# A change to a kernel

A Trainium2 kernel in raw Bass. Each change is traced through the code before it is run; then its result is given, and at the end why.

## The inputs

The reference program's inputs, by name, type and shape:

~~~text
x: float32 [16, 128, 256]
ctx_2048: float32 [16, 128, 256]
g_xattn: float32 [2]
g_ffn: float32 [2]
L0_xattn_Wq: float32 [256, 256]
L0_xattn_bq: float32 [256]
L0_xattn_Wkv: float32 [256, 512]
L0_xattn_bkv: float32 [512]
L0_xattn_Wp: float32 [256, 256]
L0_xattn_bp: float32 [256]
L0_ffn_w_norm: float32 [256]
L0_ffn_w_router: float32 [256, 32]
L0_ffn_w_gate: float32 [32, 256, 176]
L0_ffn_w_up: float32 [32, 256, 176]
L0_ffn_w_down: float32 [32, 176, 256]
L0_ffn_sw_gate: float32 [256, 704]
L0_ffn_sw_up: float32 [256, 704]
L0_ffn_sw_down: float32 [704, 256]
L0_ffn_w_shared_gate: float32 [256, 1]
L1_xattn_time_decay: float32 [256]
L1_xattn_time_first: float32 [256]
L1_ffn_gate_w: float32 [256, 8]
L1_ffn_w_gate: float32 [8, 256, 176]
L1_ffn_w_up: float32 [8, 256, 176]
L1_ffn_w_down: float32 [8, 176, 256]
L1_ffn_sw_gate: float32 [256, 352]
L1_ffn_sw_up: float32 [256, 352]
L1_ffn_sw_down: float32 [352, 256]
~~~

## The kernel

This version passes the check below. Parts that the changes do not touch are left out, as marked.

~~~python
from contextlib import ExitStack, contextmanager
import numpy as np
import concourse.bass as bass
from concourse import mybir
ALU = mybir.AluOpType
ACT = mybir.ActivationFunctionType
AX = mybir.AxisListType
F32 = mybir.dt.float32
BF16 = mybir.dt.bfloat16
F16 = mybir.dt.float16
U8 = mybir.dt.uint8
U16 = mybir.dt.uint16
U32 = mybir.dt.uint32
ds = bass.ds
P = 128
ROUND = 12582912.0
LN_EPS = 1e-5
RMS_EPS = 1e-6
FAR = float(1 << 20)
class Mark:
    def __init__(self, name, rel, loop):
        self.name, self.rel, self.loop = name, rel, loop
class Loop:
    def __init__(self, number, i, n, per, start):
        self.number, self.i, self.n, self.per, self.start, self.open = number, i, n, per, start, True
class Ledger:
    HEAD_START = 1024
    def __init__(self, nc, ctx):
        self.nc = nc
        self.engines = {"pe": nc.tensor, "dve": nc.vector, "act": nc.scalar, "pool": nc.gpsimd, "sp": nc.sync}
        self.sem = {n: ctx.enter_context(nc.semaphore(f"finished_{n}")) for n in ("pe", "dve", "act", "pool")}
        self.count = {n: self.HEAD_START for n in self.sem}
        self.loop = None
        self.loops = 0
        self.seen = {}
        for n in self.sem:
            self.engines[n].sem_inc(self.sem[n], self.HEAD_START)
    def done(self, name, instruction):
        self.count[name] += 1
        instruction.then_inc(self.sem[name], 1)
        return Mark(name, self.count[name], self.loop)
    def wait(self, waiter, marks, back=0):
# ... lines 43 to 49 left out
        for m in best.values():
# ... lines 51 to 62 left out
            else:
# ... lines 64 to 66 left out
                self.seen[key] = m.rel - back * lp.per[m.name]
            self.engines[waiter].wait_ge(self.sem[m.name], value)
    def run(self, name, after, build):
        self.wait(name, after)
        return self.done(name, build(self.engines[name]))
    @contextmanager
    def repeat(self, n, **per):
        per = {e: per.get(e, 0) for e in self.sem}
        start = dict(self.count)
        with self.nc.Fori(0, n) as i:
            self.loops += 1
            self.loop = Loop(self.loops, i, n, per, start)
            self.count = {e: 0 for e in self.sem}
            yield i
            assert self.count == per, f"counts in one iteration: {self.count}"
        self.loop.open = False
        self.loop = None
        self.count = {e: start[e] + n * per[e] for e in self.sem}
    def meet(self):
        marks = [Mark(n, self.count[n], None) for n in self.sem]
        for waiter in self.engines:
            self.wait(waiter, marks)
def program(nc, a, out, stop=None):
    x, ctx_in = a["x"], a["ctx_2048"]
    B, T, C = x.shape
    NT = B
    NTOK = NT * T
    H = 16
    HD = C // H
    CK = C // P
    NPAIR = H // 2
    KB = 64
    E0, K0, F0 = a["L0_ffn_w_gate"].shape[0], 4, a["L0_ffn_w_gate"].shape[2]
    CAP = 128
# ... lines 101 to 103 left out
    FC = F0 // 2
    G = 4
    NG = NT // G
    assert T == P and F0 == F1 and CK == 2 and NTOK == 2048
    dispatched = nc.dram_tensor("dispatched_rows", [E0 * CAP, C], F32).ap()
    answered = nc.dram_tensor("answered_rows", [E0 * CAP, C], F32).ap()
    NBLOCKS1 = -(-(NTOK * K1 // P + E1) // 8) * 8
    dispatched1 = nc.dram_tensor("dispatched_rows_1", [NBLOCKS1 * P, C], F32).ap()
    answered1 = nc.dram_tensor("answered_rows_1", [NBLOCKS1 * P, C], F32).ap()
    ZEROED = (E0 * CAP + NBLOCKS1 * P) // 512
    with ExitStack() as whole:
        led = Ledger(nc, whole)
        def sem(name):
            return whole.enter_context(nc.semaphore(name))
        def dve(after, build):
            return led.run("dve", after, build)
        def act(after, build):
            return led.run("act", after, build)
        def pool(after, build):
            return led.run("pool", after, build)
        def buffers(stack):
            return lambda name, shape, dt=F32: stack.enter_context(nc.sbuf_tensor(name, shape, dt))
        sb = buffers(whole)
        bank = whole.enter_context(nc.psum_tensor("bank", [P, 8, 512], F32))
        def flat(b0, b1):
            return bank[:, b0:b1, :].rearrange("p b n -> p (b n)")
        def matmuls(after, groups):
            led.wait("pe", after)
            for dst, terms in groups:
                for n, (lhsT, rhs) in enumerate(terms):
                    mm = nc.tensor.matmul(dst, lhsT, rhs, start=(n == 0), stop=(n == len(terms) - 1))
            return led.done("pe", mm)
        def transposes(after, pairs, ident):
            led.wait("pe", after)
            for dst, src in pairs:
                mm = nc.tensor.transpose(dst, src, ident)
            return led.done("pe", mm)
        def previous_iteration(waiter, *names):
            for n in names:
                led.wait(waiter, [Mark(n, led.loop.per[n], led.loop)], back=1)
# ... lines 144 to 164 left out
        with ExitStack() as attention:
# ... lines 166 to 173 left out
            with ExitStack() as prepare:
# ... lines 175 to 189 left out
                def fetch_tokens(g):
                    nc.sync.dma_start(x_sb[:, g * G:(g + 1) * G, :], xr[:, g * G:(g + 1) * G, :]).then_inc(s_x[g], 16)
                    nc.scalar.dma_start(ctx_sb[:, g * G:(g + 1) * G, :], cr[:, g * G:(g + 1) * G, :]).then_inc(s_ctx[g], 16)
# ... lines 193 to 212 left out
                m_z = pool([], lambda e: e.memset(zeros[:], 0.0))
                led.wait("sp", [m_z])
                for rows in [dispatched[512 * r:512 * (r + 1), :] for r in range(E0 * CAP // 512)] + \
                            [dispatched1[512 * r:512 * (r + 1), :] for r in range(NBLOCKS1 * P // 512)]:
                    nc.sync.dma_start(rows.rearrange("(p f) c -> p (f c)", p=P), zeros[:]).then_inc(s_zero, 16)
                m_eps = dve([], lambda e: e.memset(eps_ln[:], LN_EPS))
                dve([], lambda e: e.memset(eps_rms[:], RMS_EPS))
                def tile_stats(t, ready):
                    return dve(ready, lambda e: e.bn_stats(stats[:, t, :], x_sb[:, t, :]))
                def layer_stats(m, t0=0, t1=NT):
                    led.wait("dve", [m])
                    for t in range(t0, t1):
                        m = dve([], lambda e: e.bn_aggr(mv[:, t, :], stats[:, t, :]))
                    m = act([m, m_eps], lambda e: e.activation(std[:, t0:t1], mv[:, t0:t1, 1], ACT.Sqrt, bias=eps_ln[:], scale=1.0))
                    m = dve([m], lambda e: e.reciprocal(rstd[:, t0:t1], std[:, t0:t1]))
                    return dve([m], lambda e: e.scalar_tensor_tensor(nmr[:, t0:t1], mv[:, t0:t1, 0], -1.0, rstd[:, t0:t1], ALU.mult, ALU.mult))
                def first_stats(t0, t1):
                    for t in range(t0, t1):
                        if t % G == 0:
                            nc.vector.wait_ge(s_x[t // G], 16)
                        m = tile_stats(t, [])
                    return layer_stats(m, t0, t1)
# ... lines 235 to 240 left out
                M = {}
                def turned_in(src, banks, after):
                    return transposes(after, [(flat(*banks)[:, (c * G + k) * P:(c * G + k + 1) * P], src[:, k, c * P:(c + 1) * P])
                                              for c in range(CK) for k in range(G)], ident[:])
                def project(m_in, srcT, w, c0, bias, banks):
                    return matmuls(m_in, [(flat(*banks)[:, k * C:(k + 1) * C],
                                           [(ones_row[:], bias[:])] + [(srcT[:, c, k * P:(k + 1) * P], w[:, c, c0:c0 + C]) for c in range(CK)])
                                          for k in range(G)])
                def inputs(g):
                    led.wait("dve", [M.get(("turn x", g - 1)), first_stats(0, G) if g == 0 else m_stats])
                    for k in range(G):
                        t = g * G + k
                        m = dve([], lambda e: e.tensor_scalar(xn[:, k, :], x_sb[:, t, :], rstd[:, t:t + 1], nmr[:, t:t + 1], ALU.mult, ALU.add))
                    M["turn x", g] = turned_in(xn, (0, 2), [m, M.get(("v out", g - 1))])
                    M["x turned", g] = act([M["turn x", g], M.get(("q product", g - 1))],
                                           lambda e: e.copy(xnT[:].rearrange("p c n -> p (c n)"), flat(0, 2)))
                    nc.tensor.wait_ge(s_ctx[g], 16)
                    m = turned_in(ctx_sb[:, g * G:(g + 1) * G, :], (6, 8), [M.get(("k back", g - 2, 2)), M.get(("k back", g - 2, 3))])
                    M["c turned", g] = act([m], lambda e: e.copy(ctxT[:, :, g * G * P:(g + 1) * G * P], flat(6, 8).rearrange("p (c n) -> p c n", c=CK)))
                def q_products(g):
                    M["q product", g] = project([M["x turned", g], M.get(("q read", g - 1))], xnT, wq, 0, bq_row, (2, 4))
                def k_products(g):
                    cT = ctxT[:, :, g * G * P:(g + 1) * G * P]
                    M["k product", g] = project([M["c turned", g], M.get(("k read", g - 1))], cT, wkv, 0, bk_row, (4, 6))
                def v_products(g):
                    cT = ctxT[:, :, g * G * P:(g + 1) * G * P]
                    m = matmuls([], [(bank[:, c, :], [(wkv[:, k, C + c * P:C + (c + 1) * P], cT[:, k, :]) for k in range(CK)]) for c in range(CK)])
                    for c in range(CK):
                        M["v out", g] = act([m], lambda e: e.activation(vT[:, c, g * G * P:(g + 1) * G * P], bank[:, c, :], ACT.Identity,
                                                                        bias=bv[:, c:c + 1], scale=1.0))
                def value_maxima(g):
                    M["v max", g] = dve([M["v out", g]], lambda e: e.tensor_reduce(vmax[:, :, g], vT[:, :, g * G * P:(g + 1) * G * P], AX.X, ALU.max,
                                                                                   apply_absolute_value=True))
                def quantise(m_in, banks, premult, sc, rc, y):
                    src = flat(*banks).rearrange("p (t h d) -> p (t h) d", t=G, h=H)
                    m = dve([m_in], lambda e: e.tensor_reduce(rc, src, AX.X, ALU.max, apply_absolute_value=True))
                    m_s = dve([m], lambda e: e.tensor_scalar(sc, rc, premult / 127.0, 1e-8, ALU.mult, ALU.max))
                    m = dve([m_s], lambda e: e.reciprocal(rc, sc))
                    if premult != 1.0:
                        m = dve([m], lambda e: e.tensor_scalar(rc, rc, premult, None, ALU.mult))
                    m_y = dve([m], lambda e: e.tensor_tensor(y, src, rc.unsqueeze(2).broadcast_to([P, G * H, HD]), ALU.mult))
                    m = dve([m_y], lambda e: e.tensor_scalar(y, y, 127.0, -127.0, ALU.min, ALU.max))
                    return m_s, m_y, m
                def heads(buffer):
                    return buffer[:].rearrange("p t (h d) -> p (t h) d", h=H)
                def thirds(buffer, r):
                    return buffer[:, :, :, r * HD:(r + 1) * HD].rearrange("p t h d -> p (t h) d")
                def quantise_q(g):
                    sc = sq_all[:, g * G * H:(g + 1) * G * H]
                    m_s, M["q read", g], m = quantise(M["q product", g], (2, 4), 0.25, sc, small[:, 0, :], heads(y1))
                    pool([m_s], lambda e: e.tensor_scalar(nsq_all[:, g * G * H:(g + 1) * G * H], sc, -1.0, None, ALU.mult))
                    m = dve([m, M.get(("q thrice", g - 1))], lambda e: e.tensor_scalar(qint[:], y1[:], ROUND, -ROUND, ALU.add, ALU.add))
                    led.wait("act", [m, M.get(("q back", g - 1, 3))])
                    for r in range(3):
                        M["q thrice", g] = act([], lambda e: e.copy(thirds(qrep, r), heads(qint)))
                def quantise_k(g):
                    sc = small[:, 1, :]
                    _, M["k read", g], m = quantise(M["k product", g], (4, 6), 1.0, sc, small[:, 2, :], heads(y2))
                    m = dve([m], lambda e: e.tensor_scalar(y2[:], y2[:], ROUND, -ROUND, ALU.add, ALU.add))
                    m = dve([m], lambda e: e.tensor_tensor(heads(y2), heads(y2), sc.unsqueeze(2).broadcast_to([P, G * H, HD]), ALU.mult))
                    m = act([m, M.get(("k turn", g - 1, 3))], lambda e: e.copy(thirds(ksplit, 0), heads(y2)))
                    m = dve([m], lambda e: e.tensor_tensor(heads(y2), heads(y2), thirds(ksplit, 0), ALU.subtract))
                    m = act([m], lambda e: e.copy(thirds(ksplit, 1), heads(y2)))
                    M["k split", g] = dve([m], lambda e: e.tensor_tensor(thirds(ksplit, 2), heads(y2), thirds(ksplit, 1), ALU.subtract))
                def turn_back(what, g, m_in, src, put):
                    for k in range(G):
                        view = bank[:, 6 + k % 2, :].bitcast(BF16)
                        m = transposes([m_in, M.get("bank free %d" % (k % 2))],
                                       [(view[:, p * P:(p + 1) * P], src[:, k, 2 * p:2 * p + 2, :].rearrange("p h d -> p (h d)"))
                                        for p in range(NPAIR)], ident_b[:])
                        M[what + " turn", g, k] = m
                        M[what + " back", g, k] = M["bank free %d" % (k % 2)] = put(g, k, m, view.rearrange("p (a n) -> p a n", a=NPAIR))
                def put_q(g, k, m, view):
                    return act([m], lambda e: e.copy(qT_all[:, :, (g * G + k) * P:(g * G + k + 1) * P], view))
                def put_k(g, k, m, view):
                    first = g * G * P + (k // 2) * 2 * P + k % 2
                    return dve([m], lambda e: e.tensor_copy(kT[:, :, first:first + 2 * P - 1:2], view))
                inputs(0)
                m_stats = first_stats(G, NT)
# ... lines 320 to 342 left out
                sv, rv = small[:, 0, 0:CK], small[:, 1, 0:CK]
                m = dve([], lambda e: e.tensor_reduce(sv, vmax[:], AX.X, ALU.max))
                m_sv = dve([m], lambda e: e.tensor_scalar(sv, sv, 1.0 / 127.0, 1e-8, ALU.mult, ALU.max))
                m = dve([m_sv], lambda e: e.reciprocal(rv, sv))
                vint = ctx_sb[:].rearrange("p t c -> p (t c)").bitcast(BF16)[:, 0:CK * NTOK].rearrange("p (c n) -> p c n", c=CK)
                for c in range(CK):
                    mc = dve([m], lambda e: e.tensor_scalar(vT[:, c, :], vT[:, c, :], rv[:, c:c + 1], 127.0, ALU.mult, ALU.min))
                    mc = dve([mc], lambda e: e.tensor_scalar(vT[:, c, :], vT[:, c, :], -127.0, ROUND, ALU.max, ALU.add))
                    mc = dve([mc], lambda e: e.tensor_scalar(vint[:, c, :], vT[:, c, :], -ROUND, None, ALU.add))
                    for b in range(2):
                        view = bank[:, 2 * c + b, :].bitcast(BF16)
                        mt = transposes([mc], [(view[:, k * P:(k + 1) * P], vint[:, c, (8 * b + k) * P:(8 * b + k + 1) * P]) for k in range(8)], ident_b[:])
                        act([mt], lambda e: e.copy(v_sb[:, 8 * b:8 * b + 8, c * P:(c + 1) * P], view.rearrange("p (k n) -> p k n", k=8)))
                    dve([m_sv], lambda e: e.tensor_scalar(wp[:, c, :], wp[:, c, :], sv[:, c:c + 1], None, ALU.mult))
                dve([m_tanh], lambda e: e.tensor_scalar(bp_all[:], bp_all[:], tgates[:, 0:1], None, ALU.mult))
                led.meet()
            attn = sa("attn", [P, NT, C])
            weight8 = sa("weight8", [P, 3, NTOK], U8)
            turned8 = sa("turned8", [P, 3, NTOK // 256, P], U16)
            weight = sa("weight", [P, 3, NTOK // 256, P, 2], BF16)
            NBLOCK = NTOK // 512
            NHEAD = NT * H
            NBLK = NHEAD * NBLOCK
            top = sa("top", [P, NBLK])
            shift = sa("shift", [P, NHEAD])
            bias = sa("bias", [P, NHEAD])
            norm = sa("norm", [P, 2, H, 2])
            rnorm = sa("rnorm", [P, H])
            LN255 = float(np.log(255.0))
            AHEAD, BEHIND = 7, 5
            obank = bank[:, 7, 0:C]
            unit = [flat(3, 5), flat(5, 7)]
            s_blk, s_max = sem("score_blocks_for_maximum"), sem("maxima_taken")
            s_chain, s_bias = sem("bias_steps"), sem("biases_ready")
            s_unit, s_exp = sem("score_units_ready"), sem("exponentials_finished")
            s_turn = [sem(f"weights_turned_{k}") for k in range(3)]
            s_wide, s_val = sem("weights_widened"), sem("head_values_summed")
            s_out, s_ofree, s_rn = sem("tile_outputs_ready"), sem("tile_outputs_taken"), sem("normaliser_steps")
            m_bias = pool([], lambda e: e.tensor_tensor(x_sb[:], x_sb[:], bp_all[:].unsqueeze(1).broadcast_to([P, NT, C]), ALU.add))
            def half(n):
                return slice(KB * (n % 2), KB * (n % 2) + KB)
            def query(n):
                t, h = divmod(n, H)
                return qT_all[half(h), h // 2, t * P:(t + 1) * P]
            def keys(n, first):
                return kT[half(n), (n % H) // 2, first:first + 512]
            def last_reduction(block):
                return 2 * (block // 3) + (1 if block % 3 == 2 else 0)
            NRED = last_reduction(NBLK - 1) + 1
            group_of = [(0, 2), (2, 2)] + [(n, 4) for n in range(4, NHEAD, 4)]
            group_end = {last_reduction(NBLOCK * (n0 + k) - 1): (n0, k, i) for i, (n0, k) in enumerate(group_of)}
            group_index = {n: i for i, (n0, k) in enumerate(group_of) for n in range(n0, n0 + k)}
            tile_end = {last_reduction(NBLOCK * (H * (t + 1) + BEHIND + AHEAD)): t for t in range(NT)}
            def maximum_fills(pe, done, upto):
                while done < min(upto, NBLK):
                    j, k = divmod(done, 3)
                    if j > 0:
                        pe.wait_ge(s_max, 2 * j - 1 if k == 0 else 2 * j)
                    for b in range(done, min(done + (2 if k == 0 else 1), NBLK)):
                        pair, kb, parity = b // (2 * NBLOCK), b % (2 * NBLOCK) // 2, b % 2
                        n = 2 * pair + parity
                        pe.matmul(bank[:, b % 3, :], query(n), keys(n, kb * 512), start=True, stop=True).then_inc(s_blk, 1)
                        done = b + 1
                return done
            def attention_tensor(pe):
                done = maximum_fills(pe, 0, NBLOCK * AHEAD)
                for n in range(NHEAD + BEHIND):
                    for u in range(2):
                        if n < NHEAD:
                            if 2 * n + u >= 2:
                                pe.wait_ge(s_exp, 2 * n + u - 1)
                            for v in range(2):
                                mm = pe.matmul(unit[u][:, v * 512:(v + 1) * 512], query(n), keys(n, u * 1024 + v * 512), start=True, stop=True)
                            mm.then_inc(s_unit, 1)
                        done = maximum_fills(pe, done, NBLOCK * (n + AHEAD) + 2 * (u + 1))
                    m = n - BEHIND
                    if m >= 0:
                        t, h = divmod(m, H)
                        pe.wait_ge(s_wide, m + 1)
                        if h == 0 and t > 0:
                            pe.wait_ge(s_ofree, t)
                        for r in range(NT):
                            mm = pe.matmul(obank[:, h * HD:(h + 1) * HD], weight[:, m % 3, r // 2, :, r % 2], v_sb[:, r, h * HD:(h + 1) * HD],
                                           start=(r == 0), stop=(r == NT - 1))
                        mm.then_inc(s_val, 1)
                        if h == H - 1:
                            pe.wait_ge(s_val, m + 1)
                            pe.nop().then_inc(s_out, 1)
            def attention_vector(ve):
                chain = 0
                for r in range(max(max(tile_end), NRED) + 4):
                    if r < NRED:
                        first = 3 * (r // 2) + 2 * (r % 2)
                        count = min(2 if r % 2 == 0 else 1, NBLK - first)
                        ve.wait_ge(s_blk, first + count)
                        ve.tensor_reduce(top[:, first:first + count], bank[:, first % 3:first % 3 + count, :], AX.X, ALU.max).then_inc(s_max, 1)
                    if r - 1 in group_end:
                        n0, k, i = group_end[r - 1]
                        ve.wait_ge(s_max, r)
                        ve.tensor_reduce(shift[:, n0:n0 + k], top[:, NBLOCK * n0:NBLOCK * (n0 + k)].rearrange("p (a b c) -> p a c b", b=NBLOCK, c=2),
                                         AX.X, ALU.max).then_inc(s_chain, 1)
                    if r - 2 in group_end:
                        n0, k, i = group_end[r - 2]
                        ve.wait_ge(s_chain, 2 * i + 1)
                        ve.tensor_tensor(shift[:, n0:n0 + k], shift[:, n0:n0 + k], nsq_all[:, n0:n0 + k], ALU.mult).then_inc(s_chain, 1)
                    if r - 3 in group_end:
                        n0, k, i = group_end[r - 3]
                        ve.wait_ge(s_chain, 2 * i + 2)
                        ve.tensor_scalar(bias[:, n0:n0 + k], shift[:, n0:n0 + k], LN255, None, ALU.add).then_inc(s_bias, 1)
                    if r in tile_end:
                        t = tile_end[r]
                        ve.wait_ge(s_exp, 2 * H * (t + 1))
                        ve.tensor_tensor(rnorm[:], norm[:, t % 2, :, 0], norm[:, t % 2, :, 1], ALU.add).then_inc(s_rn, 1)
                    if r - 1 in tile_end:
                        ve.wait_ge(s_rn, 2 * tile_end[r - 1] + 1)
                        ve.reciprocal(rnorm[:], rnorm[:]).then_inc(s_rn, 1)
                    if r - 2 in tile_end:
                        t = tile_end[r - 2]
                        ve.wait_ge(s_rn, 2 * t + 2)
                        ve.wait_ge(s_out, t + 1)
                        ve.tensor_tensor(attn[:, t, :].rearrange("p (h d) -> p h d", h=H), obank.rearrange("p (h d) -> p h d", h=H),
                                         rnorm[:].unsqueeze(2).broadcast_to([P, H, HD]), ALU.mult).then_inc(s_ofree, 1)
            def attention_scalar(ac):
                for n in range(NHEAD):
                    t, h = divmod(n, H)
                    ac.wait_ge(s_bias, group_index[n] + 1)
                    if n >= 3:
                        ac.wait_ge(s_turn[n % 3], 16 * (n // 3))
                    if h == 0 and t >= 2:
                        ac.wait_ge(s_ofree, t - 1)
                    for u in range(2):
                        ac.wait_ge(s_unit, 2 * n + u + 1)
                        ac.activation(weight8[:, n % 3, u * 1024:(u + 1) * 1024], unit[u], ACT.Exp, bias=bias[:, n:n + 1],
                                      scale=sq_all[:, n:n + 1], accum_out=norm[:, t % 2, h, u:u + 1]).then_inc(s_exp, 1)
            def attention_sync(sp):
                for n in range(NHEAD):
                    sp.wait_ge(s_exp, 2 * n + 2)
                    if n >= 3:
                        sp.wait_ge(s_wide, n - 2)
                    sp.dma_start_transpose(turned8[:, n % 3, :, :], weight8[:, n % 3, :].bitcast(U16)).then_inc(s_turn[n % 3], 16)
            def attention_pool(po):
                for n in range(NHEAD):
                    po.wait_ge(s_turn[n % 3], 16 * (n // 3 + 1))
                    if n >= 3:
                        po.wait_ge(s_val, n - 2)
                    po.tensor_copy(weight[:, n % 3, :, :, :].rearrange("p c q two -> p (c q two)"),
                                   turned8[:, n % 3, :, :].rearrange("p c q -> p (c q)").bitcast(U8)).then_inc(s_wide, 1)
            attention_tensor(nc.tensor)
            attention_vector(nc.vector)
            attention_scalar(nc.scalar)
            attention_sync(nc.sync)
            attention_pool(nc.gpsimd)
            nc.vector.wait_ge(s_ofree, NT)
            nc.tensor.wait_ge(s_ofree, NT)
            nc.scalar.wait_ge(s_ofree, NT)
            led.meet()
            aT = sa("aT", [P, 2, CK, G * P])
            def turn_attention(g, free):
                m = transposes([free], [(flat(2 * (g % 2), 2 * (g % 2) + 2)[:, (c * G + k) * P:(c * G + k + 1) * P],
                                         attn[:, g * G + k, c * P:(c + 1) * P]) for c in range(CK) for k in range(G)], ident[:])
                return [act([m], lambda e: e.copy(aT[:, g % 2, 0, :], bank[:, 2 * (g % 2), :])),
                        dve([m], lambda e: e.tensor_copy(aT[:, g % 2, 1, :], bank[:, 2 * (g % 2) + 1, :]))]
            added = {}
            turned = {0: turn_attention(0, None)}
            for g in range(NG):
                out_banks = flat(4 + 2 * (g % 2), 6 + 2 * (g % 2))
                if g + 1 < NG:
                    turned[g + 1] = turn_attention(g + 1, product if g else None)
                product = matmuls(turned[g] + [added.get(g - 2)], [(out_banks[:, k * C:(k + 1) * C],
                                                                    [(aT[:, g % 2, c, k * P:(k + 1) * P], wp[:, c, :]) for c in range(CK)])
# ... lines 513 to 518 left out
            led.meet()
        def turn_and_route(make, rows, destT, w=None, n=0, logits=None):
            made = {g: make(g) for g in range(2)}
            read, copied = {}, {}
            for g in range(NG + 1):
                if g < NG:
                    b = 2 * (g % 2)
                    m = transposes([made[g]] + read.get(g - 2, []), [(flat(b, b + 2)[:, (c * G + k) * P:(c * G + k + 1) * P], rows[:, g * G + k, c * P:(c + 1) * P])
                                                                     for c in range(CK) for k in range(G)], ident[:])
                    read[g] = [act([m], lambda e: e.copy(destT[:, 0, g * G * P:(g + 1) * G * P], bank[:, b, :])),
                               dve([m], lambda e: e.tensor_copy(destT[:, 1, g * G * P:(g + 1) * G * P], bank[:, b + 1, :]))]
                    if g + 2 < NG:
                        made[g + 2] = make(g + 2)
                if w is not None and g > 0:
                    r = g - 1
                    m = matmuls(read[r] + [copied.get(r - 2)], [(bank[:, 4 + r % 2, k * n:(k + 1) * n],
# ... lines 535 to 537 left out
        def load(s, dst, src):
            nc.sync.dma_start(dst, src).then_inc(s, 16)
        def silu_times_up(after, rhs, gate_w, up_w, widths, hT, sil, free):
            mh = None
            for c, w in enumerate(widths):
                b = free["n"] % 2
                free["n"] += 1
                mg = matmuls(after + [free["gate", b]], [(bank[0:w, b, :], [(gate_w(c, k), rhs(k)) for k in range(CK)])])
                mu = matmuls([free["up", b]], [(bank[0:w, 2 + b, :], [(up_w(c, k), rhs(k)) for k in range(CK)])])
                ms = act([mg, free["up", b]], lambda e: e.activation(sil[0:w, b, :], bank[0:w, b, :], ACT.Silu))
                mh = dve([ms, mu, free["hidden"]], lambda e: e.tensor_tensor(hT[0:w, c, :], sil[0:w, b, :], bank[0:w, 2 + b, :], ALU.mult))
                free["gate", b], free["up", b] = ms, mh
            return mh
        def nothing_read():
            return {("gate", 0): None, ("gate", 1): None, ("up", 0): None, ("up", 1): None, "hidden": None, "n": 0}
        def top_experts(sr, logits, E, K, tag, ready):
            pr = sr(tag + "pr", [P, NT, E])
            top8, idx8 = sr(tag + "top8", [P, NT, 8]), sr(tag + "idx8", [P, NT, 8], U32)
# ... lines 556 to 575 left out
            return top8, hot, m
        def route(tag, stack, logits, E, K, ready, capacity, dest, wts, owner=None, put=None):
            s = buffers(stack)
            before, every = s(tag + "before", [P, P], BF16), s(tag + "every", [P, P], BF16)
# ... lines 580 to 640 left out
            return m_d
        def dispatch(s_done, dest, K, rows, target, m_d):
            led.wait("pool", [m_d])
            for t in range(NT):
                for k in range(K):
                    nc.gpsimd.indirect_dma_start(out=target, out_offset=bass.IndirectOffsetOnAxis(ap=dest[:, t, k:k + 1], axis=0),
                                                 in_=rows[:, t, :], in_offset=None, bounds_check=target.shape[0] - 1,
                                                 oob_is_err=False).then_inc(s_done, 16)
# ... lines 649 to 663 left out
        def expert_blocks(tag, stack, nblocks, source, target, load_weights, weights):
# ... lines 665 to 671 left out
            for s in range(STORES):
                nc.scalar.nop().then_inc(s_ey[s], 16)
            order = []
            for s in range(TURN + 2):
# ... lines 676 to 687 left out
            with led.repeat(nblocks // TURN, **count) as i:
                m = {}
                def need(waiter, *steps):
                    for step, s in steps:
                        if s >= 0:
                            led.wait(waiter, [m[step, s]])
                        else:
                            engine, rel = place[step, s + TURN]
                            led.wait(waiter, [Mark(engine, rel, led.loop)], back=1)
                def fetch(s):
                    need("sp", ("answer", s - SLOTS))
                    load(s_ew[s % SLOTS], erow[:, s % SLOTS, :], source[ds((i * TURN + s) * P, P), :])
                    return 16 * (1 + load_weights(s % SLOTS, i * TURN + s, s_ew[s % SLOTS]))
                def rows(s):
                    n = fetched.pop(s)
                    nc.tensor.wait_ge(s_ew[s % SLOTS], n)
                    nc.tensor.nop().then_inc(s_ew[s % SLOTS], -n)
                    need("pe", ("rowsT", s - 2))
                    mt = transposes([], [(bank[:, s % 2, c * P:(c + 1) * P], erow[:, s % SLOTS, c * P:(c + 1) * P]) for c in range(CK)], ident[:])
                    need("act", ("hidden", s - 2))
                    m["rowsT", s] = act([mt], lambda e: e.copy(erowT[:, s % 2, :, :].rearrange("p c n -> p (c n)"), bank[:, s % 2, 0:CK * P]))
                def hidden(s):
                    gate_up, _ = weights(s % SLOTS, i * TURN + s)
                    need("pe", ("rowsT", s), ("h", s - 2))
                    m["hidden", s] = matmuls([], [(bank[:, 2 + s % 2, 0:F2], [(erowT[:, s % 2, k, :], gate_up(k)) for k in range(CK)])])
                    need("act", ("hidden", s), ("h", s - 2))
                    m["silu", s] = act([], lambda e: e.activation(esil[:, s % 2, :], bank[:, 2 + s % 2, 0:F0], ACT.Silu))
                    need("dve", ("silu", s), ("turn", s - 2))
                    m["h", s] = dve([], lambda e: e.tensor_tensor(eh[:, s % 2, :], esil[:, s % 2, :], bank[:, 2 + s % 2, F0:F2], ALU.mult))
                def turn(s):
                    need("pe", ("h", s), ("hT", s - 2))
                    m["turn", s] = transposes([], [(bank[0:FC, 4 + s % 2, c * P:(c + 1) * P], eh[:, s % 2, c * FC:(c + 1) * FC]) for c in range(2)], ident[:])
                    need("dve", ("turn", s), ("answer", s - 2))
                    m["hT", s] = dve([], lambda e: e.tensor_copy(ehT[:, s % 2, :, :].rearrange("p c n -> p (c n)"), bank[0:FC, 4 + s % 2, 0:2 * P]))
                def answer(s):
                    _, down = weights(s % SLOTS, i * TURN + s)
                    need("pe", ("hT", s), ("y", s - 2))
                    m["answer", s] = matmuls([], [(bank[:, 6 + s % 2, 0:C], [(ehT[:, s % 2, c, :], down(c)) for c in range(2)])])
                    nc.scalar.wait_ge(s_ey[s % STORES], 16)
                    nc.scalar.nop().then_inc(s_ey[s % STORES], -16)
                    m["y", s] = act([m["answer", s]], lambda e: e.copy(yrow[:, s % STORES, :], bank[:, 6 + s % 2, 0:C]))
                    led.wait("act", [m["y", s]])
                    nc.scalar.dma_start(target[ds((i * TURN + s) * P, P), :], yrow[:, s % STORES, :]).then_inc(s_ey[s % STORES], 16)
# ... lines 731 to 736 left out
        def combine(tag, stack, K, source, dest, wts, acc, tgate, shared, store=None):
# ... lines 738 to 740 left out
            for t in range(NT):
                for k in range(K):
                    nc.gpsimd.indirect_dma_start(out=got[:, t, k, :], out_offset=None, in_=source,
                                                 in_offset=bass.IndirectOffsetOnAxis(ap=dest[:, t, k:k + 1], axis=0),
                                                 bounds_check=source.shape[0] - 1, oob_is_err=False).then_inc(s_got[t], 16)
            def add(first, after=()):
                m = {}
                led.wait("dve", after)
# ... lines 749 to 771 left out
        with ExitStack() as ffn:
# ... lines 773 to 781 left out
            def shared0(i, before_acc=(), between=None):
                return shared_block(i, xT, lambda c, k: swg[:, k, c * P:(c + 1) * P], lambda c, k: swu[:, k, c * P:(c + 1) * P],
                                    lambda c: swd[:, c, :], WID0, hT, sil, acc, sgate, list(before_acc), between)
            with ExitStack() as routing:
# ... lines 786 to 797 left out
                m = [pool([], lambda e: e.memset(swg[:, :, FS0:], 0.0)), pool([], lambda e: e.memset(swu[:, :, FS0:], 0.0)),
                     pool([], lambda e: e.memset(swd[:, NW0 - 1, :], 0.0))]
                led.wait("sp", m)
                load(s_wf, swg[:, :, 0:FS0], a["L0_ffn_sw_gate"].rearrange("(c p) n -> p c n", p=P))
                load(s_wf, swu[:, :, 0:FS0], a["L0_ffn_sw_up"].rearrange("(c p) n -> p c n", p=P))
# ... lines 803 to 814 left out
                def scaled(g):
                    for t in range(g * G, (g + 1) * G):
                        m = dve([], lambda e: e.scalar_tensor_tensor(rows0[:, t, :], acc[:, t, :], rinv[:, t:t + 1], wn[:], ALU.mult, ALU.mult))
                    return m
# ... lines 819 to 839 left out
                def load_expert(s, e, signal):
                    load(signal, wgu[:, s, :, 0, :], a["L0_ffn_w_gate"][e].rearrange("(c p) n -> p c n", p=P))
                    load(signal, wgu[:, s, :, 1, :], a["L0_ffn_w_up"][e].rearrange("(c p) n -> p c n", p=P))
                    load(signal, wdn[:, s, :, :], a["L0_ffn_w_down"][e].rearrange("(c p) n -> p c n", p=FC))
                    return 3
# ... lines 845 to 847 left out
            with ExitStack() as combining:
                last_stats = combine("c0_", combining, K0, answered, dest, wts, acc, tgates[:, 2:3], shared0)
                led.meet()
        def normalised(rows, m_stats):
            led.wait("dve", [m_stats])
            def make(g):
                for t in range(g * G, (g + 1) * G):
                    m = dve([], lambda e: e.tensor_scalar(rows[:, t, :], x_sb[:, t, :], rstd[:, t:t + 1], nmr[:, t:t + 1], ALU.mult, ALU.add))
                return m
            return make
# ... lines 858 to 919 left out
        s_out = sem("output_stored")
        WID1 = [P] * (FS1 // P) + ([FS1 % P] if FS1 % P else [])
        with ExitStack() as ffn1:
# ... lines 923 to 932 left out
            def shared1(i, before_acc=(), between=None):
                return shared_block(i, xT1, lambda c, k: v1g[:, k, c * P:c * P + WID1[c]], lambda c, k: v1u[:, k, c * P:c * P + WID1[c]],
                                    lambda c: v1d[0:WID1[c], c, :], WID1, hT1, sil1, acc1, None, list(before_acc), between)
            with ExitStack() as routing1:
# ... lines 937 to 944 left out
                for e in range(E1):
                    load(s_w1, w1gu[:, e, :, 0:F1], a["L1_ffn_w_gate"][e].rearrange("(c p) n -> p c n", p=P))
                    load(s_w1, w1gu[:, e, :, F1:], a["L1_ffn_w_up"][e].rearrange("(c p) n -> p c n", p=P))
                    load(s_w1, w1d[:, e, :, :], a["L1_ffn_w_down"][e].rearrange("(c p) n -> p c n", p=FC))
                nc.tensor.wait_ge(s_v1, 16 * (3 + len(WID1)))
                m_stats = layer_stats(last_stats)
                turn_and_route(normalised(rows1, m_stats), rows1, xT1, w1r, E1, logits1)
# ... lines 952 to 962 left out
            with ExitStack() as experts1:
                nc.tensor.wait_ge(s_w1, 16 * 3 * E1)
                expert_of = {}
                def weights1(s, block):
                    if s not in expert_of or expert_of[s][0] is not led.loop or expert_of[s][2] == 2:
                        expert_of[s] = [led.loop, nc.tensor.value_load(owner[0:1, ds(block, 1)], min_val=0, max_val=E1 - 1), 0]
                    expert_of[s][2] += 1
                    r = expert_of[s][1]
                    return lambda k: w1gu[:, r, k, :], lambda c: w1d[:, r, c, :]
                expert_blocks("x1_", experts1, NBLOCKS1, dispatched1, answered1, lambda s, block, signal: 0, weights1)
                led.meet()
                def store(t, m):
                    led.wait("sp", [m])
                    nc.sync.dma_start(outr[:, t:t + G, :], x_sb[:, t:t + G, :]).then_inc(s_out, 16)
                combine("c1_", experts1, K1, answered1, dest1, wts1, acc1, tgates[:, 3:4], shared1, store)
                nc.sync.wait_ge(s_out, 16 * NG)
                led.meet()
def kernel(**inputs):
# ... lines 981 to 985 left out
    for name, value in inputs.items():
        arrays[f"in_{name}"] = _np.ascontiguousarray(value)
        args[name] = nc.dram_tensor(f"in_{name}", arrays[f"in_{name}"].shape, mybir.dt.from_np(arrays[f"in_{name}"].dtype),
                                    kind="ExternalInput").ap()
    result = nc.dram_tensor("result", inputs["x"].shape, F32, kind="ExternalOutput").ap()
# ... lines 991 to 993 left out
~~~

## The check

Each version is built for the chip and then run in the instruction-level simulator with its race detector on. The run must end, and the outputs must be finite and agree with the reference within bounds. A version can fail by a data race, a semaphore race, a deadlock, NaN or inf, wrong values, a read of memory that it has not written, or a refusal by the build. The simulator fills memory that was never written with NaN and refuses most reads of bytes that still belong to an earlier tile.

## Change 1, to the kernel above

~~~diff
--- before.py
+++ after.py
@@ -360,108 +360,105 @@
             weight8 = sa("weight8", [P, 3, NTOK], U8)
             turned8 = sa("turned8", [P, 3, NTOK // 256, P], U16)
             weight = sa("weight", [P, 3, NTOK // 256, P, 2], BF16)
+            query2 = sa("query2", [P, 2, H, P], BF16)
             NBLOCK = NTOK // 512
             NHEAD = NT * H
             NBLK = NHEAD * NBLOCK
+            NUNIT = 2 * NHEAD
             top = sa("top", [P, NBLK])
+            half_top = sa("half_top", [P, 2, 2, 2, 2])
             shift = sa("shift", [P, NHEAD])
             bias = sa("bias", [P, NHEAD])
             norm = sa("norm", [P, 2, H, 2])
-            rnorm = sa("rnorm", [P, H])
+            rnorm = sa("rnorm", [P, 2, H])
             LN255 = float(np.log(255.0))
-            AHEAD, BEHIND = 7, 5
-            obank = bank[:, 7, 0:C]
+            LEAD, BEHIND = 7 * NBLOCK, 5
             unit = [flat(3, 5), flat(5, 7)]
             s_blk, s_max = sem("score_blocks_for_maximum"), sem("maxima_taken")
             s_chain, s_bias = sem("bias_steps"), sem("biases_ready")
             s_unit, s_exp = sem("score_units_ready"), sem("exponentials_finished")
             s_turn = [sem(f"weights_turned_{k}") for k in range(3)]
             s_wide, s_val = sem("weights_widened"), sem("head_values_summed")
-            s_out, s_ofree, s_rn = sem("tile_outputs_ready"), sem("tile_outputs_taken"), sem("normaliser_steps")
+            s_ofree, s_rn, s_rnv = sem("tile_outputs_taken"), sem("normalisers_added"), sem("normalisers_inverted")
+            s_qz, s_q2 = sem("padded_queries_zeroed"), [sem(f"padded_queries_copied_{k}") for k in range(2)]
             m_bias = pool([], lambda e: e.tensor_tensor(x_sb[:], x_sb[:], bp_all[:].unsqueeze(1).broadcast_to([P, NT, C]), ALU.add))
             def half(n):
                 return slice(KB * (n % 2), KB * (n % 2) + KB)
-            def query(n):
-                t, h = divmod(n, H)
-                return qT_all[half(h), h // 2, t * P:(t + 1) * P]
-            def keys(n, first):
-                return kT[half(n), (n % H) // 2, first:first + 512]
             def last_reduction(block):
                 return 2 * (block // 3) + (1 if block % 3 == 2 else 0)
             NRED = last_reduction(NBLK - 1) + 1
             group_of = [(0, 2), (2, 2)] + [(n, 4) for n in range(4, NHEAD, 4)]
-            group_end = {last_reduction(NBLOCK * (n0 + k) - 1): (n0, k, i) for i, (n0, k) in enumerate(group_of)}
             group_index = {n: i for i, (n0, k) in enumerate(group_of) for n in range(n0, n0 + k)}
-            tile_end = {last_reduction(NBLOCK * (H * (t + 1) + BEHIND + AHEAD)): t for t in range(NT)}
-            def maximum_fills(pe, done, upto):
-                while done < min(upto, NBLK):
-                    j, k = divmod(done, 3)
+            tile_end = {last_reduction(NBLOCK * (H * (t + 1) + BEHIND + 2) + LEAD): t for t in range(NT)}
+            def fill_maxima(pe, block, count):
+                for b in range(block, min(block + count, NBLK)):
+                    j, k = divmod(b, 3)
                     if j > 0:
-                        pe.wait_ge(s_max, 2 * j - 1 if k == 0 else 2 * j)
-                    for b in range(done, min(done + (2 if k == 0 else 1), NBLK)):
-                        pair, kb, parity = b // (2 * NBLOCK), b % (2 * NBLOCK) // 2, b % 2
-                        n = 2 * pair + parity
-                        pe.matmul(bank[:, b % 3, :], query(n), keys(n, kb * 512), start=True, stop=True).then_inc(s_blk, 1)
-                        done = b + 1
-                return done
+                        pe.wait_ge(s_max, 2 * j - 1 if k < 2 else 2 * j)
+                    pair, kb, parity = b // (2 * NBLOCK), b % (2 * NBLOCK) // 2, b % 2
+                    n = 2 * pair + parity
+                    t, h = divmod(n, H)
+                    pe.matmul(bank[:, b % 3, :], qT_all[half(h), h // 2, t * P:(t + 1) * P], kT[half(h), h // 2, kb * 512:(kb + 1) * 512],
+                              start=True, stop=True).then_inc(s_blk, 1)
+                return min(block + count, NBLK)
+            def fill_unit(pe, u):
+                if u >= NUNIT:
+                    return u
+                n, first = u // 2, u % 2 * 1024
+                t, h = divmod(n, H)
+                if u % (2 * H) == 0:
+                    pe.wait_ge(s_q2[t % 2], 32 * (t // 2 + 1))
+                if u >= 2:
+                    pe.wait_ge(s_exp, u - 1)
+                for v in range(2):
+                    mm = pe.matmul(unit[u % 2][:, v * 512:(v + 1) * 512], query2[:, t % 2, h, :],
+                                   kT[:, h // 2, first + v * 512:first + (v + 1) * 512], start=True, stop=True)
+                mm.then_inc(s_unit, 1)
+                return u + 1
+            def sum_values(pe, step, count, u):
+                ready = NT * (u // 2 - BEHIND if u < NUNIT else NHEAD)
+                for step in range(step, max(step, min(step + count, ready))):
+                    m, r = divmod(step, NT)
+                    t, h = divmod(m, H)
+                    if r == 0:
+                        pe.wait_ge(s_wide, m + 1)
+                        if h == 0 and t > 1:
+                            pe.wait_ge(s_ofree, t - 1)
+                    o = bank[:, 7, t % 2 * C + h * HD:t % 2 * C + (h + 1) * HD]
+                    mm = pe.matmul(o, weight[:, m % 3, r // 2, :, r % 2], v_sb[:, r, h * HD:(h + 1) * HD], start=(r == 0), stop=(r == NT - 1))
+                    if r == NT - 1:
+                        mm.then_inc(s_val, 1)
+                    step += 1
+                return step
             def attention_tensor(pe):
-                done = maximum_fills(pe, 0, NBLOCK * AHEAD)
-                for n in range(NHEAD + BEHIND):
-                    for u in range(2):
-                        if n < NHEAD:
-                            if 2 * n + u >= 2:
-                                pe.wait_ge(s_exp, 2 * n + u - 1)
-                            for v in range(2):
-                                mm = pe.matmul(unit[u][:, v * 512:(v + 1) * 512], query(n), keys(n, u * 1024 + v * 512), start=True, stop=True)
-                            mm.then_inc(s_unit, 1)
-                        done = maximum_fills(pe, done, NBLOCK * (n + AHEAD) + 2 * (u + 1))
-                    m = n - BEHIND
-                    if m >= 0:
-                        t, h = divmod(m, H)
-                        pe.wait_ge(s_wide, m + 1)
-                        if h == 0 and t > 0:
-                            pe.wait_ge(s_ofree, t)
-                        for r in range(NT):
-                            mm = pe.matmul(obank[:, h * HD:(h + 1) * HD], weight[:, m % 3, r // 2, :, r % 2], v_sb[:, r, h * HD:(h + 1) * HD],
-                                           start=(r == 0), stop=(r == NT - 1))
-                        mm.then_inc(s_val, 1)
-                        if h == H - 1:
-                            pe.wait_ge(s_val, m + 1)
-                            pe.nop().then_inc(s_out, 1)
+                block, u, step = fill_maxima(pe, 0, LEAD), 0, 0
+                while block < NBLK or u < NUNIT or step < NT * NHEAD:
+                    block = fill_maxima(pe, block, 2)
+                    u = fill_unit(pe, u)
+                    block = fill_maxima(pe, block, 1)
+                    step = sum_values(pe, step, 8, u)
+                    block = fill_maxima(pe, block, 2)
+                    u = fill_unit(pe, u)
+                    block = fill_maxima(pe, block, 1)
+                    step = sum_values(pe, step, 8, u)
+                    u = fill_unit(pe, u)
+                    step = sum_values(pe, step, 8, u)
             def attention_vector(ve):
-                chain = 0
-                for r in range(max(max(tile_end), NRED) + 4):
+                for r in range(max(max(tile_end), NRED) + 1):
                     if r < NRED:
                         first = 3 * (r // 2) + 2 * (r % 2)
                         count = min(2 if r % 2 == 0 else 1, NBLK - first)
                         ve.wait_ge(s_blk, first + count)
                         ve.tensor_reduce(top[:, first:first + count], bank[:, first % 3:first % 3 + count, :], AX.X, ALU.max).then_inc(s_max, 1)
-                    if r - 1 in group_end:
-                        n0, k, i = group_end[r - 1]
-                        ve.wait_ge(s_max, r)
-                        ve.tensor_reduce(shift[:, n0:n0 + k], top[:, NBLOCK * n0:NBLOCK * (n0 + k)].rearrange("p (a b c) -> p a c b", b=NBLOCK, c=2),
-                                         AX.X, ALU.max).then_inc(s_chain, 1)
-                    if r - 2 in group_end:
-                        n0, k, i = group_end[r - 2]
-                        ve.wait_ge(s_chain, 2 * i + 1)
-                        ve.tensor_tensor(shift[:, n0:n0 + k], shift[:, n0:n0 + k], nsq_all[:, n0:n0 + k], ALU.mult).then_inc(s_chain, 1)
-                    if r - 3 in group_end:
-                        n0, k, i = group_end[r - 3]
-                        ve.wait_ge(s_chain, 2 * i + 2)
-                        ve.tensor_scalar(bias[:, n0:n0 + k], shift[:, n0:n0 + k], LN255, None, ALU.add).then_inc(s_bias, 1)
                     if r in tile_end:
                         t = tile_end[r]
-                        ve.wait_ge(s_exp, 2 * H * (t + 1))
-                        ve.tensor_tensor(rnorm[:], norm[:, t % 2, :, 0], norm[:, t % 2, :, 1], ALU.add).then_inc(s_rn, 1)
-                    if r - 1 in tile_end:
-                        ve.wait_ge(s_rn, 2 * tile_end[r - 1] + 1)
-                        ve.reciprocal(rnorm[:], rnorm[:]).then_inc(s_rn, 1)
-                    if r - 2 in tile_end:
-                        t = tile_end[r - 2]
-                        ve.wait_ge(s_rn, 2 * t + 2)
-                        ve.wait_ge(s_out, t + 1)
-                        ve.tensor_tensor(attn[:, t, :].rearrange("p (h d) -> p h d", h=H), obank.rearrange("p (h d) -> p h d", h=H),
-                                         rnorm[:].unsqueeze(2).broadcast_to([P, H, HD]), ALU.mult).then_inc(s_ofree, 1)
+                        ve.wait_ge(s_rn, t + 1)
+                        ve.reciprocal(rnorm[:, t % 2, :], rnorm[:, t % 2, :]).then_inc(s_rnv, 1)
+                        ve.wait_ge(s_rnv, t + 1)
+                        ve.wait_ge(s_val, H * (t + 1))
+                        ve.tensor_tensor(attn[:, t, :].rearrange("p (h d) -> p h d", h=H),
+                                         bank[:, 7, t % 2 * C:(t % 2 + 1) * C].rearrange("p (h d) -> p h d", h=H),
+                                         rnorm[:, t % 2, :].unsqueeze(2).broadcast_to([P, H, HD]), ALU.mult).then_inc(s_ofree, 1)
             def attention_scalar(ac):
                 for n in range(NHEAD):
                     t, h = divmod(n, H)
@@ -469,24 +466,59 @@
                     if n >= 3:
                         ac.wait_ge(s_turn[n % 3], 16 * (n // 3))
                     if h == 0 and t >= 2:
-                        ac.wait_ge(s_ofree, t - 1)
+                        ac.wait_ge(s_rn, t - 1)
                     for u in range(2):
                         ac.wait_ge(s_unit, 2 * n + u + 1)
                         ac.activation(weight8[:, n % 3, u * 1024:(u + 1) * 1024], unit[u], ACT.Exp, bias=bias[:, n:n + 1],
                                       scale=sq_all[:, n:n + 1], accum_out=norm[:, t % 2, h, u:u + 1]).then_inc(s_exp, 1)
+            def pad_queries(sp, t):
+                for parity in range(2):
+                    rows = slice(KB * parity, KB * parity + KB)
+                    sp.dma_start(query2[rows, t % 2, parity:H:2, :], qT_all[rows, :, t * P:(t + 1) * P]).then_inc(s_q2[t % 2], 16)
             def attention_sync(sp):
+                sp.wait_ge(s_qz, 1)
+                pad_queries(sp, 0)
                 for n in range(NHEAD):
+                    t, h = divmod(n, H)
+                    if h == 1 and t + 1 < NT:
+                        sp.wait_ge(s_exp, 2 * H * t)
+                        pad_queries(sp, t + 1)
                     sp.wait_ge(s_exp, 2 * n + 2)
                     if n >= 3:
                         sp.wait_ge(s_wide, n - 2)
                     sp.dma_start_transpose(turned8[:, n % 3, :, :], weight8[:, n % 3, :].bitcast(U16)).then_inc(s_turn[n % 3], 16)
+            def make_biases(po, i):
+                n0, k = group_of[i]
+                b = i % 2
+                blocks = top[:, NBLOCK * n0:NBLOCK * (n0 + k)].rearrange("p (a f s c) -> p a f s c", f=2, s=2, c=2)
+                halves = half_top[:, b, 0:k // 2, :, :]
+                sh = shift[:, n0:n0 + k]
+                po.wait_ge(s_max, last_reduction(NBLOCK * (n0 + k) - 1) + 1)
+                po.tensor_tensor(halves, blocks[:, :, 0, :, :], blocks[:, :, 1, :, :], ALU.max).then_inc(s_chain, 1)
+                po.wait_ge(s_chain, 3 * i + 1)
+                po.tensor_tensor(sh.rearrange("p (a c) -> p a c", c=2), halves[:, :, 0, :], halves[:, :, 1, :], ALU.max).then_inc(s_chain, 1)
+                po.wait_ge(s_chain, 3 * i + 2)
+                po.tensor_tensor(sh, sh, nsq_all[:, n0:n0 + k], ALU.mult).then_inc(s_chain, 1)
+                po.wait_ge(s_chain, 3 * i + 3)
+                po.tensor_scalar(bias[:, n0:n0 + k], sh, LN255, None, ALU.add).then_inc(s_bias, 1)
             def attention_pool(po):
+                po.memset(query2[:], 0.0).then_inc(s_qz, 1)
+                for i in range(3):
+                    make_biases(po, i)
                 for n in range(NHEAD):
+                    if n % 4 == 1 and n // 4 + 3 < len(group_of):
+                        make_biases(po, n // 4 + 3)
                     po.wait_ge(s_turn[n % 3], 16 * (n // 3 + 1))
                     if n >= 3:
                         po.wait_ge(s_val, n - 2)
                     po.tensor_copy(weight[:, n % 3, :, :, :].rearrange("p c q two -> p (c q two)"),
                                    turned8[:, n % 3, :, :].rearrange("p c q -> p (c q)").bitcast(U8)).then_inc(s_wide, 1)
+                    t, h = divmod(n, H)
+                    if h == H - 1:
+                        if t >= 2:
+                            po.wait_ge(s_ofree, t - 1)
+                        po.wait_ge(s_exp, 2 * (n + 1))
+                        po.tensor_tensor(rnorm[:, t % 2, :], norm[:, t % 2, :, 0], norm[:, t % 2, :, 1], ALU.add).then_inc(s_rn, 1)
             attention_tensor(nc.tensor)
             attention_vector(nc.vector)
             attention_scalar(nc.scalar)
~~~

### Trace

1. Hunks in order.
 - Declarations: `query2` is added (8192 bytes per partition), with `half_top` (64 bytes) and a second `rnorm` slot (64 bytes). `obank` goes, and so do `s_out`, `query` and `keys`. `s_rnv`, `s_qz` and `s_q2` arrive.
 - Tensor: `fill_maxima` (banks 0-2), `fill_unit` (banks 3-6, full 128-row contraction) and `sum_values` (bank 7, column half `t % 2`) are interleaved.
 - Vector: the bias chain is removed; one block per tile inverts and scales.
 - Scalar: norm reuse now waits on `s_rn`.
 - Sync: `pad_queries` DMAs are added.
 - Pool: a memset, `make_biases` and the norm addition are added.

2. Are the score banks reused safely? `pe.wait_ge(s_max, 2 * j - 1 if k < 2 else 2 * j)`. Block 3 (j=1, k=0) needs s_max 1, which is reduction 0 over blocks 0 and 1. Block 4 needs the same. Block 5 needs 2, which is reduction 1 over block 2. Block 1023 has j=341, k=0 and needs 681; reduction 680 covers blocks 1020 and 1021. Each bank's reader has finished. Consecutive blocks use different banks. Closed.

3. Is `query2` written before it is read? Pool runs `po.memset(query2[:], 0.0).then_inc(s_qz, 1)`, sync waits for it, and two DMAs of 64 partitions fill odd and even heads. Source `qT_all[rows, :, t*P:...]` and destination are both [64, 8, 128]. PE waits `32 * (t // 2 + 1)`: 32 for t=0 and t=1, 64 for t=2, 256 for t=15. That is the whole total of both DMAs, so a partial fill cannot meet it; the Trainium skill's DMA page warns about waits that later increments can fill. Could the t=2 DMAs add early? They are issued after `s_exp >= 32`, so tile 0's units, which followed the wait for 32, are done. That same wait protects slot 0 from overwrite. The padded rows are zero, and the other head's key rows are the same finite rows the maxima use. Closed.

4. Are the bias operands right? Eight blocks of a pair are ordered key block, then parity; `(a f s c)` with f=s=c=2 gives key block 2f+s and parity c. For k=2, a is 1; for k=4, a is 2, which fits `half_top`. All operands are SBUF, so GpSimd may touch them. Waits 3i+1, 3i+2 and 3i+3 stand between each dependent pair. The next group writes the other `half_top` slot and other `shift` columns. `top` is read after `s_max` reaches last_reduction+1. Closed by those waits.

5. Can the engines block one another? LEAD is 28 blocks. After u units PE has issued at least 28+2u blocks (30 at u=1, 33 at u=2, 34 at u=3).
 - Start: groups 0 and 1 need blocks up to 15; group 2 needs block 31. Units 0 and 1 go without `s_exp`, and heads 0-3 have biases, so block 31 is reached.
 - Middle: at n=4q+1 Pool wants group q+3, blocks below 16q+48. `s_wide` is 4q+1, so transposes reach head 4q+3 and exponentials head 4q+6. PE first stops on `s_wide` for head 4q+1, at u of about 8q+14, with about 16q+56 blocks issued. Reductions can proceed.
 - Tile end: vector stops at block 64(t+1)+56. Tile t's sums finish near u=2(16(t+1)+5)+1, about 64(t+1)+50 blocks. The last group that needs is made at n=16t+13 and needs blocks below 64(t+1)+32.
 - Last: t=15 gives block 1080, r=720, past NRED=683; the loop runs 721 trips. PE then has `ready = NT * NHEAD` and drains.
 No cycle was found.

6. Is `sum_values` counted correctly? `range(step, max(step, ...))` with `step += 1` in the body returns the last index plus one, or the old step when empty. Eight steps per unit make sixteen per head, matching `ready`. `s_val` rises on the last matmul of each head. A start flag clears bits over bank 7, but each head's group ends before the next begins, and finished data keeps its values. Closed.

7. Are norm and `rnorm` ordered? Pool adds tile t after `s_exp >= 2(n+1)`; scalar reuses the norm slot at tile t after `s_rn >= t-1`, when tile t-2 has been added. Pool overwrites rnorm slot t%2 after `s_ofree >= t-1`, when tile t-2 has been scaled. Vector waits `s_rn`, then `s_rnv`. Closed.

8. What orders PE against vector in bank 7? Previously `h == 0 and t > 0` waited `s_ofree >= t`, so no sum of tile t began before tile t-1 was read. Now it is `if h == 0 and t > 1: pe.wait_ge(s_ofree, t - 1)`. Tile 1 has no such wait; tile 2 waits for 1; tile 15 waits for 14, which says only that tile 13 was read. Columns 0-255 and 256-511 are disjoint, but 512 fp32 make one 2 KiB bank. Both touch partitions 0-127.

9. Does another wait keep them apart? Vector reads tile 0 after `s_val >= 16`. PE, having raised 16, needs only `s_wide >= 17` for head 16. Pool's head 16 needs `s_turn[1]` and `s_val >= 14`; its previous `s_rn` addition does not wait for vector's scaling at t=0. So PE may write columns 256-271 of bank 7 while vector's `tensor_tensor` reads columns 0-255. Vector's read is placed at block 120 (r=80), about eight blocks after head 15 starts being eligible, roughly two heads of work, so tile 1's first sums fall beside it. The `s_max` waits on PE do not help: blocks up to three past the last reduced one may be issued, and sums in between need no new maximum.

10. Does disjointness save it? The Trainium skill's PSUM page says that a TensorE write and a VectorE read in one bank and quadrant at once collide even at disjoint columns, with no arbitration; readers can get wrong data. It asks for guarding by bank. The two accesses in step 8 have no ordering in either direction, for each of fifteen tile changes.

11. The remaining places: removed `s_out` is replaced by the direct `s_val` wait, a completion on the matmul itself. The final `s_ofree` waits stay. The total SBUF sum cannot be formed from the printed lines; 8.1 KiB is added.

12. Weighing: waits, indices and values close, apart from bank 7. The forecast is a PSUM bank conflict between vector's scaling of tile t and PE's first sums of tile t+1, unordered by construction. The residual doubt is whether the detector judges by bank or by bytes; by bytes the version would pass.

Verdict before the run: it fails with a data race (chance of passing: 39 in 100).

### Result

The version was refused by the build.

~~~text
AssertionError: tensor_tensor on nc.gpsimd: max with in0 dt.float32, in1 dt.float32 and out dt.float32 has no Pool-engine datapath: with a floating-point out the Pool engine runs only pow, or add, subtract and mult on floating-point inputs (neuron-cc: NCC_IBIR766 "the Pool engine only supports pow/add/subtract/mult for float TensorTensor", or NCC_IXCG966 / NCC_IXCG083 when in0 is a 32- or 64-bit integer); use nc.vector.tensor_tensor
  line 1023, in kernel: program(nc, args, result)
  line 526, in program: attention_pool(nc.gpsimd)
  line 507, in attention_pool: make_biases(po, i)
  line 497, in make_biases: po.tensor_tensor(halves, blocks[:, :, 0, :, :], blocks[:, :, 1, :, :], ALU.max).then_inc(s_chain, 1)
~~~

## Trying a fix

The message says that the Pool engine has no datapath for a `tensor_tensor` with `ALU.max` and floating-point output. `make_biases` issues two: `top` into `half_top` (the one refused, line 497), then `half_top` into `shift`. Moving the bias chain from vector to Pool set this off. A repair can form the maximum elsewhere. One vector `tensor_reduce` per group, with its own semaphore, leaves multiply and add on Pool; `s_chain` cannot be shared, because vector may run a group ahead. Bank 7, steps 8 to 10 of the trace, needs mending too: the first sum of tile t can wait for `s_ofree >= t`. With that wait PE stops at 64t+52 to 64t+54 issued blocks, while vector scales tile t-1 only after block 64t+56. The scaling must therefore move earlier, to block 64t+48.

~~~diff
--- before.py
+++ after.py
@@ -367,5 +367,4 @@
             NUNIT = 2 * NHEAD
             top = sa("top", [P, NBLK])
-            half_top = sa("half_top", [P, 2, 2, 2, 2])
             shift = sa("shift", [P, NHEAD])
             bias = sa("bias", [P, NHEAD])
@@ -377,4 +376,5 @@
             s_blk, s_max = sem("score_blocks_for_maximum"), sem("maxima_taken")
             s_chain, s_bias = sem("bias_steps"), sem("biases_ready")
+            s_shift = sem("head_maxima_ready")
             s_unit, s_exp = sem("score_units_ready"), sem("exponentials_finished")
             s_turn = [sem(f"weights_turned_{k}") for k in range(3)]
@@ -389,6 +389,7 @@
             NRED = last_reduction(NBLK - 1) + 1
             group_of = [(0, 2), (2, 2)] + [(n, 4) for n in range(4, NHEAD, 4)]
+            group_end = {last_reduction(NBLOCK * (n0 + k) - 1): (n0, k) for n0, k in group_of}
             group_index = {n: i for i, (n0, k) in enumerate(group_of) for n in range(n0, n0 + k)}
-            tile_end = {last_reduction(NBLOCK * (H * (t + 1) + BEHIND + 2) + LEAD): t for t in range(NT)}
+            tile_end = {last_reduction(NBLOCK * (H * (t + 1) + BEHIND) + LEAD): t for t in range(NT)}
             def fill_maxima(pe, block, count):
                 for b in range(block, min(block + count, NBLK)):
@@ -423,6 +424,6 @@
                     if r == 0:
                         pe.wait_ge(s_wide, m + 1)
-                        if h == 0 and t > 1:
-                            pe.wait_ge(s_ofree, t - 1)
+                        if h == 0 and t > 0:
+                            pe.wait_ge(s_ofree, t)
                     o = bank[:, 7, t % 2 * C + h * HD:t % 2 * C + (h + 1) * HD]
                     mm = pe.matmul(o, weight[:, m % 3, r // 2, :, r % 2], v_sb[:, r, h * HD:(h + 1) * HD], start=(r == 0), stop=(r == NT - 1))
@@ -451,4 +452,9 @@
                         ve.wait_ge(s_blk, first + count)
                         ve.tensor_reduce(top[:, first:first + count], bank[:, first % 3:first % 3 + count, :], AX.X, ALU.max).then_inc(s_max, 1)
+                    if r - 1 in group_end:
+                        n0, k = group_end[r - 1]
+                        ve.wait_ge(s_max, r)
+                        ve.tensor_reduce(shift[:, n0:n0 + k], top[:, NBLOCK * n0:NBLOCK * (n0 + k)].rearrange("p (a b c) -> p a c b", b=NBLOCK, c=2),
+                                         AX.X, ALU.max).then_inc(s_shift, 1)
                     if r in tile_end:
                         t = tile_end[r]
@@ -490,15 +496,8 @@
             def make_biases(po, i):
                 n0, k = group_of[i]
-                b = i % 2
-                blocks = top[:, NBLOCK * n0:NBLOCK * (n0 + k)].rearrange("p (a f s c) -> p a f s c", f=2, s=2, c=2)
-                halves = half_top[:, b, 0:k // 2, :, :]
                 sh = shift[:, n0:n0 + k]
-                po.wait_ge(s_max, last_reduction(NBLOCK * (n0 + k) - 1) + 1)
-                po.tensor_tensor(halves, blocks[:, :, 0, :, :], blocks[:, :, 1, :, :], ALU.max).then_inc(s_chain, 1)
-                po.wait_ge(s_chain, 3 * i + 1)
-                po.tensor_tensor(sh.rearrange("p (a c) -> p a c", c=2), halves[:, :, 0, :], halves[:, :, 1, :], ALU.max).then_inc(s_chain, 1)
-                po.wait_ge(s_chain, 3 * i + 2)
+                po.wait_ge(s_shift, i + 1)
                 po.tensor_tensor(sh, sh, nsq_all[:, n0:n0 + k], ALU.mult).then_inc(s_chain, 1)
-                po.wait_ge(s_chain, 3 * i + 3)
+                po.wait_ge(s_chain, i + 1)
                 po.tensor_scalar(bias[:, n0:n0 + k], sh, LN255, None, ALU.add).then_inc(s_bias, 1)
             def attention_pool(po):
~~~

No maximum is left on Pool, and the vector reduction is the form that the passing kernel used. The main risk is deadlock. Before vector scales tile t it has reduced block 64(t+1)+48, so PE may issue 64(t+1)+52 blocks, just what it issues before finishing the tile's sums. Group reductions need at most 16q+50 blocks, against 16q+56 issued at PE's stop. SBUF space and the padded-query copies remain unproved by a run. Chance of passing: 80 in 100.

The patched version passed the check.

The run confirms that the patched version builds and passes; it was not run on a chip. Taking the maximum on vector cures the refusal. The bank 7 wait, tested only together with it, supplies an order missing from the code; whether the check would report its absence is not shown. The patch gives up the maximum on Pool and the overlap of one tile's scaling with the next tile's sums, so the `t % 2` column halves bring no overlap. Block 64t+48 is early enough, but "must" is too strong: a few later blocks would also do. The try's "just what it issues" is also too exact: when PE finishes tile t's sums it has issued between 64(t+1)+50 and 64(t+1)+52 blocks, so 64(t+1)+52 is the most it needs.

## Why change 1 failed

The deciding rule comes from the build: with a floating-point output, Pool's `tensor_tensor` runs only pow, or add, subtract and mult on floating-point inputs. The Trainium skill's GPSIMD page lists elementwise add, mul and max on Pool as slower, which reads as legal; for max the build says otherwise. Before the change the vector engine took the group maximum, so the rule did not bear on it.

On a chip. The build refuses this version, so no program exists and nothing reaches a chip.

The trace in hindsight. Step 4 went wrong. It said "All operands are SBUF, so GpSimd may touch them" and closed on the waits, so it tested memory access, layout and ordering but assumed that Pool runs `ALU.max` on float32. The printed code showed engine, operation and types together: `top`, `half_top` and `shift` are allocated by `sa` with no dtype argument, while their U8 and BF16 neighbours name one. Knowledge of Pool's operation list decides the case before any schedule matters.

Steps 8 to 10 named a second fault, PE and vector meeting in bank 7. An order is missing in the printed code, though not where step 9 puts it. Vector's scaling of tile 0 comes after its wait for 122 on `s_blk`, and PE issues all of head 16's sums before block 121, so the writes to columns 256-271 are ordered before that read. The sums that PE issues after block 123, in the second half of head 17 and the first half of head 18, are not ordered against it. Whether the checker would report that was not run, because the build stopped first. The patched version does not have it: its wait makes each tile's first sums follow the previous tile's scaling.

Steps 10 and 12 carry step 9's misplacement on. Step 10 denies any order in either direction, and step 12 calls PE's first sums of tile t+1 unordered, but the sums of that tile's first head are ordered before the scaling at every tile change, and only a short stretch of later sums is not. Step 12's forecast and the verdict named a data race, while the build refused the version before any run.

To carry over. When a change moves an elementwise operation to Pool, check the ALU operation together with its input and output types, besides memory and ordering: a floating-point `tensor_tensor` with max is refused there.
